# A change to a kernel

A Trainium2 kernel in raw Bass for eight cores. Each change is traced through the code before it is run; then its result is given, and at the end why.

## The inputs

From the reference program:

~~~python
kernel_name = 'mk_adj_ffn_d2_adj_r2_12b235'
~~~

The reference program's inputs, by name, type and shape, before any split over the cores:

~~~text
x: float32 [2048, 128]
adj: int32 [2048, 2048]
L0_gnn_Wq: float32 [128, 128]
L0_gnn_bq: float32 [128]
L0_gnn_Wk: float32 [128, 128]
L0_gnn_bk: float32 [128]
L0_gnn_Wv: float32 [128, 128]
L0_gnn_bv: float32 [128]
L0_ffn_router_w: float32 [8, 128]
L0_ffn_w1: float32 [8, 128, 128]
L0_ffn_b1: float32 [8, 128]
L0_ffn_w2: float32 [8, 128, 128]
L0_ffn_b2: float32 [8, 128]
L1_gnn_W: float32 [128, 128]
L1_gnn_a: float32 [256, 1]
L1_ffn_Wg: float32 [128, 8]
L1_ffn_bg: float32 [8]
L1_ffn_bias: float32 [8]
L1_ffn_W1: float32 [8, 128, 256]
L1_ffn_b1: float32 [8, 256]
L1_ffn_W2: float32 [8, 256, 128]
L1_ffn_b2: float32 [8, 128]
~~~

## The kernel

This version passes the check below. Parts that the changes do not touch are left out, as marked.

~~~python
import numpy as np
import concourse.bass as bass
from concourse import mybir
from contextlib import ExitStack
P = 128
N = 2048
D = 128
TILES = N // P
GROUP = 4
GROUPS = TILES // GROUP
PAIR = 2
GW = GROUP * P
CHUNKS = N // GW
EXPERTS = 8
WSCALE = 64.0
MASKED = -9.0e15
# ... lines 17 to 25 stand in the diff
    ctx = ExitStack()
    with ctx:
        def sb(name, shape, dt=f32):
            return ctx.enter_context(nc.sbuf_tensor(name, shape, dt))
        def sem(name):
            return ctx.enter_context(nc.semaphore(name))
# ... lines 32 to 42 left out
        pT = sb("pT", [P, 2, TILES, PAIR * P])
# ... lines 44 to 48 left out
        oT = sb("oT", [P, GW])
# ... lines 50 to 53 left out
        ident = sb("ident", [P, P])
# ... lines 55 to 64 left out
        w2a = sb("w2a", [P, EXPERTS, D])
        w1b_raw = sb("w1b_raw", [P, EXPERTS * 2 * D])
        w1b = sb("w1b", [P, 2, EXPERTS * 2 * D], f16)
        w2b = sb("w2b", [P, EXPERTS * 2 * D])
        bq = sb("bq", [P, 1])
        bqs = sb("bqs", [P, 1])
        bk = sb("bk", [P, 1])
# ... lines 72 to 78 stand in the diff
        acol = sb("acol", [P, 2])
        wT = raw[:, 12 * D:13 * D]
        w_acol = sb("w_acol", [P, 2])
        w_arep = sb("w_arep", [P, P])
        wa_col = sb("wa_col", [P, 2, 1], f16)
# ... lines 84 to 92 left out
        gates = sb("gates", [P, TILES, EXPERTS])
        gate_slot = sb("gate_slot", [P, GROUP, EXPERTS])
        gt = {n: sb(f"gt_{n}", [P, GROUP, EXPERTS])
              for n in ("logit", "w1", "first", "rest", "w2", "second")}
        gm = {n: sb(f"gm_{n}", [P, GROUP]) for n in ("max", "at1", "max2", "at2", "sum", "e2", "gate1", "gate2")}
        cT = sb("cT", [EXPERTS, GW])
# ... lines 99 to 105 stand in the diff
        rest_loaded = sem("rest_loaded")
        late_w_loaded = sem("late_w_loaded")
        w1b_hi, w1b_lo = sem("w1b_hi"), sem("w1b_lo")
        split_hi = sem("split_hi")
        split_lo = sem("split_lo")
        bias_made = sem("bias_made")
# ... lines 112 to 115 left out
        def held(eng, *waits):
            for s, n in waits:
                need(eng, s, n)
        class NormChain:
            def __init__(self, name):
                self.stats = sb(f"{name}_stats", [P, GROUP, 6])
# ... lines 122 to 132 stand in the diff
                self.lo_done = sem(f"{name}_lo_done")
        SPLIT3 = ((0, 0), (1, 0), (0, 1))
        pre = NormChain("pre")
        post = NormChain("post")
        att_neg = post.xn
        def norm_stats(dve, ch, i, g, *ready, tiles=GROUP):
            held(dve, (ch.aggregated, GROUP * i), *ready)
            for u in range(tiles):
                dve.bn_stats(ch.stats[:, u, :], x[:, GROUP * g + u, :]).then_inc(ch.stats_done, 1)
            held(dve, (ch.stats_done, GROUP * i + tiles),
                 (ch.centred, GROUP * i), (ch.var_done, i))
            for u in range(tiles):
                dve.bn_aggr(ch.mv[:, u, :], ch.stats[:, u, :]).then_inc(ch.aggregated, 1)
        def norm_rstd(gp, ch, i, tiles=GROUP):
            held(gp, (ch.aggregated, GROUP * i + tiles), (ch.rstd_done, i))
            gp.tensor_scalar(ch.var[:, 0:tiles], ch.mv[:, 0:tiles, 1], EPS, None, ALU.add).then_inc(ch.var_done, 1)
            held(gp, (ch.var_done, i + 1), (ch.centred, GROUP * i))
            gp.tensor_tensor(ch.rstd[:, 0:tiles], ch.var[:, 0:tiles], minus_half[:, 0:tiles], ALU.pow).then_inc(ch.rstd_done, 1)
        def norm_centre_dve(dve, ch, i, g, tiles=GROUP):
            held(dve, (ch.rstd_done, i + 1), (ch.turned, i))
# ... lines 153 to 158 stand in the diff
                mm = pe.transpose(bank[b][:, u * P:(u + 1) * P], ch.xn[:, u, :], ident[:, :])
            mm.then_inc(ch.turned, 1)
        def norm_hi(act, ch, i, g, b, tiles=GROUP):
            held(act, (ch.turned, i + 1))
            act.activation(xT[:, g, 0, 0:tiles * P], bank[b][:, 0:tiles * P], ACT.Copy).then_inc(ch.hi_done, 1)
        def norm_lo(dve, ch, i, g, b, tiles=GROUP):
            held(dve, (ch.hi_done, i + 1))
            cols = slice(0, tiles * P)
            dve.tensor_tensor(xT[:, g, 1, cols], bank[b][:, cols], xT[:, g, 0, cols], ALU.subtract)\
               .then_inc(ch.lo_done, 1)
# ... lines 169 to 171 left out
        q_ready, k_ready, v_ready = sem("q_ready"), sem("k_ready"), sem("v_ready")
        q_float, k_float = sem("q_float"), sem("k_float")
        q_hi, k_hi = sem("q_hi"), sem("k_hi")
        q_lo, k_lo, v_done = sem("q_lo"), sem("k_lo"), sem("v_done")
        v_hi, v_lo = sem("v_hi"), sem("v_lo")
        QSCALE = float(D) ** -0.5
        QKV_BANKS = ((0, 1, 2), (3, 6, 7))
        def tiles_in(g):
            return range(GROUP * g, GROUP * g + GROUP)
        def first_stats_dve(dve, g):
            dve.wait_ge(x_loaded[g], 16)
            for n in tiles_in(g):
                dve.bn_stats(first["stats"][:, n, :], x[:, n, :]).then_inc(post.stats_done, 1)
# ... lines 185 to 187 left out
        def first_rstd_gp(gp, g):
            mine = slice(GROUP * g, GROUP * (g + 1))
# ... lines 190 to 193 left out
            gp.tensor_tensor(first["rstd"][:, mine], first["var"][:, mine], minus_half[:, :], ALU.pow)\
# ... lines 195 to 200 left out
                dve.tensor_scalar(first_xn[g % 2][:, n % GROUP, :], x[:, n, :], first["mv"][:, n, 0:1],
                                  first["rstd"][:, n:n + 1], ALU.subtract, ALU.mult).then_inc(post.centred, 1)
        def first_turn_pe(pe, g):
# ... lines 204 to 206 left out
            for u in range(GROUP):
                mm = pe.transpose(bank[4 + g % 2][:, u * P:(u + 1) * P], first_xn[g % 2][:, u, :], ident[:, :])
# ... lines 209 to 339 left out
        def spill(eng, who, A, g, u, quarters=range(QUARTERS)):
            n, pair = GROUP * g + u, 2 * g + u // 2
            for q in quarters:
                src = bank[4 + q % 2][:, :].rearrange("p (j i) -> p j i", i=P)
                keys, rows = slice(4 * q, 4 * q + 4), slice((u % 2) * P, (u % 2 + 1) * P)
# ... lines 345 to 358 left out
        def values_pe(pe, A, pair, w, part, parts):
# ... lines 360 to 362 left out
            for j in range(part * step, part * step + step):
                for n, (s, t) in enumerate(SPLIT3):
                    mm = pe.matmul(bank[6 + w][:, 0:PAIR * P], v16[:, j, s, :], pT16[:, w, j, t, :],
# ... lines 366 to 372 left out
        def turn_back_pe(pe, A, pair, w):
            held(pe, (A.s["out_copied"], pair + 1))
            for t in range(PAIR):
                mm = pe.transpose(bank[6 + w][:, t * P:(t + 1) * P],
                                  oT[:, (PAIR * w + t) * P:(PAIR * w + t + 1) * P], ident[:, :])
            mm.then_inc(A.s["out_turned"], 1)
        def pair_x(pair):
            return x[:, bass.ts(pair, PAIR), :]
        def elu_act(act, A, pair, w):
            held(act, (A.s["out_turned"], pair + 1), (A.s["inverted"], PAIR * (pair + 1)), (A.s["x_done"], pair - 1))
            for t in range(PAIR):
                turned, share = bank[6 + w][:, t * P:(t + 1) * P], rinv_of(PAIR * pair + t)
                act.activation(att[:, PAIR * w + t, :], turned, ACT.Relu, scale=share)
                act.activation(att_neg[:, PAIR * w + t, :], turned, ACT.Exp, scale=share).then_inc(A.s["normed"], 1)
        def elu_dve(dve, A, pair, w):
            held(dve, (A.s["normed"], PAIR * (pair + 1)))
            mine = slice(PAIR * w, PAIR * w + PAIR)
            dve.scalar_tensor_tensor(pair_x(pair), att_neg[:, mine, :], 1.0, pair_x(pair), ALU.min, ALU.add)\
               .then_inc(A.s["added"], 1)
            held(dve, (A.s["added"], pair + 1))
            dve.scalar_tensor_tensor(pair_x(pair), att[:, mine, :], -1.0, pair_x(pair), ALU.add, ALU.add)\
               .then_inc(A.s["x_done"], 1)
# ... lines 395 to 400 stand in the diff
            gw = (g0, g1)[layer]
            for u in range(tiles):
                for n, (s, t) in enumerate(SPLIT3):
                    mm = pe.matmul(bank[b][:, u * EXPERTS:(u + 1) * EXPERTS],
                                   xT[:, g, s, u * P:(u + 1) * P], gw[:, t, :], start=n == 0, stop=n == 2)
            mm.then_inc(logits_ready, 1)
        def wide(t, tiles):
            return t[:, 0:tiles].unsqueeze(2).broadcast_to([P, tiles, EXPERTS])
        def gate_dve(dve, layer, i, g, b, k, tiles=GROUP):
# ... lines 410 to 412 left out
            def after(steps, *others):
                held(dve, (gate_step, GATE_STEPS * i + steps), *others)
# ... lines 415 to 461 left out
            elif k == 14:
                after(13)
                ins = dve.tensor_tensor(M["gate2"], M["e2"], M["gate1"], ALU.mult)
            elif k == 15:
                after(13)
                ins = dve.tensor_tensor(T["first"], T["first"], wide(gm["gate1"], tiles), ALU.mult)
            elif k == 16:
# ... lines 469 to 510 stand in the diff
            held(pe, (pre.lo_done, i + 1), (fired, m + 1 - HIDDEN_BANKS))
            for n, (s, t) in enumerate(SPLIT3):
                mm = pe.matmul(bank[b][:, :], w1a[:, s, e, :], xT[:, g, t, :], start=n == 0, stop=n == 2)
            mm.then_inc(hidden, 1)
        def fire_act(act, g, e):
            m = EXPERTS * g + e
# ... lines 517 to 566 stand in the diff
        def w_a_dve(dve):
            dve.wait_ge(w_a_ready, 1)
            dve.tensor_copy(w_acol[:, :], bank[6][:, 0:2]).then_inc(w_a_copied, 1)
            dve.wait_ge(w_a_copied, 1)
            dve.tensor_scalar(w_arep[:, :], ident[:, :], 0.0, w_acol[:, 1:2], ALU.mult, ALU.add).then_inc(w_a_rep, 1)
        def b_pe(pe, g):
            held(pe, (post.lo_done, GROUPS + g + 1))
            for n, (s, t) in enumerate(SPLIT3):
                mm = pe.matmul(bank[6][:, :], wa_rep[:, s, :], xT[:, g, t, :], start=n == 0, stop=n == 2)
            mm.then_inc(b_ready, 1)
# ... lines 577 to 582 left out
        def wh_pe(pe, g):
            held(pe, (a_done, 1), (b_done, 2 * (g + 1)))
            for u in range(GROUP):
                for n, (s, t) in enumerate(SPLIT3):
                    mm = pe.matmul(bank[6][:, u * P:(u + 1) * P], xT[:, g, s, u * P:(u + 1) * P],
                                   wa[:, t, :], start=n == 0, stop=n == 2)
            mm.then_inc(wh_ready, 1)
# ... lines 590 to 593 left out
        def a_pe(pe):
            held(pe, (b_done, 2))
            for u in range(OWN):
                for n, (s, t) in enumerate(SPLIT3):
                    mm = pe.matmul(bank[6][:, u:u + 1], xT[:, 0, s, u * P:(u + 1) * P], wa_col[:, t, :],
# ... lines 599 to 621 left out
        FIRST_BANK, PRE_BANK, POST_BANK = 3, 7, 6
# ... lines 623 to 625 left out
        def attention_pe(pe):
# ... lines 627 to 634 left out
            for g in range(GROUPS):
                last = g == GROUPS - 1
# ... lines 637 to 657 left out
            values_pe(pe, A, pairs - 1, 1, 1, 4)
            hidden_pe(pe, 0, 0, 2)
# ... lines 660 to 673 stand in the diff
                last = g == GROUPS - 1
                for u in range(GROUP):
                    pair, w, there = before(g, u, 2)
                    if not (last and u + 1 >= GROUP):
# ... lines 678 to 684 left out
                    if last and u == GROUP - 1:
                        norm_lo(dve, pre, i, 0, FIRST_BANK)
                    spill(dve, "dve", A, g, u, (2, 3))
# ... lines 688 to 704 stand in the diff
            split_act(act, early_splits[LOADED:])
            for g in range(GROUPS):
                last = g == GROUPS - 1
                for u in range(GROUP):
# ... lines 709 to 719 left out
                    if last and u == 0:
                        act.wait_ge(late_w_loaded, 32)
                        act.activation(w1b[:, 0, :], w1b_raw[:, :], ACT.Copy, scale=WSCALE).then_inc(w1b_hi, 1)
            pairs = TILES // PAIR
            out_act(act, A, pairs - 2, 0)
            for e in range(3):
# ... lines 726 to 739 stand in the diff
        def post_at(g):
            return POST_AT_LAST if g == LAST else POST_AT
        def experts_pe(pe, g):
            for e in range(EXPERTS + 1):
                if g < LAST and e == PRE_AT["turn"]:
# ... lines 745 to 760 stand in the diff
            norm_turn(pe, post, GROUPS + j, POST_BANK, (at[0].s["normed"], TILES), (wh_done, j))
        def post_pe(pe, j, e, when):
            if e == when["turn"]:
                post_turn_pe(pe, j)
            if e == when["b"]:
# ... lines 766 to 768 left out
            if e == when["wh"]:
                wh_pe(pe, j)
        def experts_act(act, g):
# ... lines 772 to 781 stand in the diff
                if g > 0:
                    post_act(act, g - 1, e, post_at(g))
                if e + AHEAD < EXPERTS and not begun(g, e + AHEAD):
                    fire_act(act, g, e + AHEAD)
                elif g < LAST and EXPERTS <= e + AHEAD < EXPERTS + AHEAD:
                    fire_act(act, g + 1, e + AHEAD - EXPERTS)
        LATE_ELU_AT = 3
        LATE_PAIRS = (TILES // PAIR - 2, TILES // PAIR - 1)
        def post_act(act, j, e, when):
            if e == when["hi"]:
                norm_hi(act, post, GROUPS + j, j, POST_BANK)
            if e == when["b"]:
                b_act(act, j)
            if j == 0 and e == when["a"]:
                a_act(act)
# ... lines 797 to 824 stand in the diff
                    dve.scalar_tensor_tensor(w1b[:, 1, half], w1b_raw[:, half], WSCALE, w1b[:, 0, half],
                                             ALU.mult, ALU.subtract).then_inc(w1b_lo, 1)
                if g == 0 and e == LATE_ELU_AT + 1:
# ... lines 828 to 833 left out
        own = {k: sem(f"own_{k}") for k in (
# ... lines 835 to 837 left out
        OWN_W = OWN * P
        OWN_OUT_BANKS = 3
        OWN_BIAS_BANK = 6
        I1 = GROUPS
        FRONT, BACK = range(CHUNKS - 1), range(CHUNKS - 1, CHUNKS)
        OWN_STEPS = [(u, q) for part in (FRONT, BACK) for u in range(OWN) for q in part]
        TURN_BANKS = (0, 1, 5)
        OUT_BANKS = ((2, 3), (4, 7))
# ... lines 846 to 923 left out
        def own_values_pe(pe, part, u):
            chunks = (FRONT, BACK)[part]
            held(pe, (wh_done, chunks.stop))
            for q in chunks:
                held(pe, own_spilled(OWN_STEPS.index((u, q))))
                for t in tiles_in(q):
                    mm = pe.matmul(bank[OUT_BANKS[part][u]][:, 0:D], pT[:, 0, t, u * P:(u + 1) * P], v[:, t, :],
# ... lines 931 to 952 left out
        def own_hidden_pe(pe, e):
            b = e % 3
            held(pe, (pre.lo_done, I1 + 1), (own["fired"], 2 * (e - 2)))
            for k in range(2):
                for n, (s, t) in enumerate(SPLIT3):
                    mm = pe.matmul(bank[b][:, k * OWN_W:(k + 1) * OWN_W], w1b[:, s, (2 * e + k) * P:(2 * e + k + 1) * P],
                                   xT[:, 0, t, 0:OWN_W], start=n == 0, stop=n == 2)
                mm.then_inc(own["hidden"], 1)
        def own_fire_act(act, e):
            for k in range(2):
                m = 2 * e + k
                held(act, (own["hidden"], 2 * (e + 1)))
                act.activation(own_hid[m], bank[e % 3][:, k * OWN_W:(k + 1) * OWN_W], ACT.Relu,
                               bias=b1b[:, m:m + 1], scale=1.0 / WSCALE).then_inc(own["fired"], 1)
        def own_mix_pe(pe, e):
            b = 3 + e % OWN_OUT_BANKS
            held(pe, (own["fired"], 2 * (e + 1)), (own["weighed_in"], OWN * (e + 1 - OWN_OUT_BANKS)))
            for u in range(OWN):
                for k in range(2):
                    m = 2 * e + k
                    mm = pe.matmul(bank[b][:, u * P:(u + 1) * P], own_hid[m][:, u * P:(u + 1) * P],
                                   w2b[:, m * D:(m + 1) * D], start=k == 0, stop=k == 1)
# ... lines 975 to 981 stand in the diff
                   .then_inc(own["weighed_in"], 1)
        block = ctx.enter_context(nc.Block())
        @block.sync
        def _(sp):
            for t in range(GROUPS):
                sp.dma_start(x[:, GROUP * t:GROUP * t + GROUP, :],
                             a["x"][GW * t:GW * (t + 1), :].rearrange("(u p) d -> p u d", p=P)).then_inc(x_loaded[t], 16)
            A = at[0]
            adj_load(sp, A, 0, 0)
            adj_load(sp, A, 0, 1)
# ... lines 992 to 1000 stand in the diff
                adj_load(sp, A, n // GROUP, n % GROUP)
            sp.dma_start(w1b_raw[:, :], a["w1b"]).then_inc(late_w_loaded, 16)
            sp.dma_start(w2b[:, :], a["w2b"]).then_inc(late_w_loaded, 16)
            sp.wait_ge(own["weighed_in"], OWN * EXPERTS)
            stored = sem("stored")
            sp.dma_start(out.rearrange("(u p) d -> p u d", p=P), x[:, 0:OWN, :]).then_inc(stored, 16)
            sp.wait_ge(stored, 16)
        @block.gpsimd
        def _(gp):
            gp.memset(minus_half[:, :], -0.5).then_inc(consts_made, 1)
            gp.memset(ident[:, :], 0.0).then_inc(consts_made, 1)
            for e in range(EXPERTS):
# ... lines 1013 to 1020 stand in the diff
            q_lo_gp(gp, 0)
            for g in range(1, GROUPS):
# ... lines 1023 to 1027 left out
            for g in range(GROUPS):
                v_lo_gp(gp, g)
# ... lines 1030 to 1052 stand in the diff
        def _(act):
            for dst, name in ((w_raw, "wqkv"), (bq[:, :], "bq"), (bk[:, :], "bk")):
                act.dma_start(dst, a[name]).then_inc(qkv_w_loaded, 16)
# ... lines 1056 to 1064 left out
            for g in range(GROUPS):
                v_hi_act(act, g)
            attention_act(act)
            for g in range(GROUPS):
                experts_act(act, g)
            for u in range(OWN):
                own_exp_act(act, 0, u)
            norm_hi(act, post, GROUPS + LAST, LAST, POST_BANK)
            own_spill(act, "act", 2)
            b_act(act, LAST)
# ... lines 1075 to 1083 left out
                own_elu_act(act, u)
            norm_hi(act, pre, I1, 0, PRE_BANK, tiles=OWN)
# ... lines 1086 to 1092 stand in the diff
            first_turn_pe(pe, 0)
            first_turn_pe(pe, 1)
# ... lines 1095 to 1097 left out
                if g + 2 < GROUPS:
                    first_turn_pe(pe, g + 2)
            attention_pe(pe)
            for g in range(GROUPS):
                experts_pe(pe, g)
            for c in range(2):
                own_turn_pe(pe, c)
            post_turn_pe(pe, LAST)
            own_turn_pe(pe, 2)
            b_pe(pe, LAST)
# ... lines 1108 to 1116 left out
            norm_turn(pe, pre, I1, PRE_BANK, (own["normed"], OWN), tiles=OWN)
            gates_pe(pe, 1, I1, 0, PRE_BANK, tiles=OWN)
            pe.wait_ge(w1b_lo, 2)
            for e in range(3):
# ... lines 1121 to 1129 stand in the diff
        @block.vector
        def _(dve):
# ... lines 1132 to 1137 left out
            dve.tensor_scalar(bqs[:, :], bq[:, :], QSCALE, None, ALU.mult).then_inc(bias_made, 1)
# ... lines 1139 to 1148 left out
                    mask_dve(dve, at[0], 0, g)
                v_dve(dve, g)
# ... lines 1151 to 1159 stand in the diff
            own_scores_dve(dve, LAST)
            own_max_dve(dve, 1)
# ... lines 1162 to 1171 left out
            norm_stats(dve, pre, I1, 0, (own["x_done"], OWN), tiles=OWN)
            norm_centre_dve(dve, pre, I1, 0, tiles=OWN)
            norm_lo(dve, pre, I1, 0, PRE_BANK, tiles=OWN)
            for k in range(GATE_STEPS + 1):
# ... lines 1176 to 1183 stand in the diff
    from concourse import mybir
    import concourse.bacc as bacc
# ... lines 1186 to 1210 left out
    n, rows = i["x"].shape[0], i["x"].shape[0] // CORES
# ... lines 1212 to 1225 left out
~~~

## The check

Each version is built for the chip and then run in the instruction-level simulator with its race detector on. The run must end, and the outputs must be finite and agree with the reference within bounds. A version can fail by a data race, a semaphore race, a deadlock, NaN or inf, wrong values, a read of memory that it has not written, or a refusal by the build. The simulator fills memory that was never written with NaN and refuses most reads of bytes that still belong to an earlier tile. The race detector takes semaphore waits and drains, with what follows from them, as order. Queue order serves between TensorE's matmuls and transposes, except in the row-tile case below; on another engine it does not order a compute instruction's write after an earlier compute instruction's read, whatever the distance. It also counts as data races, when nothing orders them, two engines on one PSUM bank and 32-partition quadrant, reads included; two matmuls from different row tiles of one tiling mode into one bank and quadrant; and two Pool instructions in which different Q7 cores both read or both write the same 16 partitions, the cores being counted from each operand's start partition. A wait on an engine's compute instruction covers its earlier compute instructions. Most reads of SBUF or PSUM bytes last written under another tensor's name are refused, padding included.

## Change 1, to the kernel above

~~~diff
--- before.py
+++ after.py
@@ -17,9 +17,11 @@
 SLOPE = 0.2
 EPS = 1e-5
 H_RING = 8
+QUAD = 32
+TERMS = 3
+TALL = QUAD * TERMS
 OWN = 2
 CORES = TILES // OWN
-Y_RING = 4
 def two_layer_graph_moe(nc, a, out):
     f32, f16, bf16, i32 = mybir.dt.float32, mybir.dt.float16, mybir.dt.bfloat16, mybir.dt.int32
     ALU, ACT, AX = mybir.AluOpType, mybir.ActivationFunctionType, mybir.AxisListType
@@ -72,7 +74,14 @@
         bvb = sb("bvb", [P, D])
         b1a = sb("b1a", [P, EXPERTS])
         b1b = sb("b1b", [P, 2 * EXPERTS])
-        b2a = sb("b2a", [EXPERTS, D])
+        b2a = sb("b2a", [TALL, D])
+        b2_split = sb("b2_split", [TALL, 2, D], f16)
+        ident16 = sb("ident16", [P, P], f16)
+        pick_row = sb("pick_row", [TALL, EXPERTS])
+        pick = sb("pick", [TALL, EXPERTS, P], f16)
+        gate_terms = sb("gate_terms", [P, GROUP, TALL], f16)
+        gate_rest = sb("gate_rest", [P, GROUP, EXPERTS])
+        gate_rows = sb("gate_rows", [TALL, 2, GW], f16)
         b2b = sb("b2b", [EXPERTS, D])
         gbias = sb("gbias", [P, EXPERTS])
         gbias2 = sb("gbias2", [P, EXPERTS])
@@ -99,7 +108,7 @@
         bank = [ctx.enter_context(nc.psum_tensor(f"bank{i}", [P, GW], f32)) for i in range(8)]
         def tiles_of(b):
             return bank[b][:, :].rearrange("p (u d) -> p u d", d=D)
-        consts_made = sem("consts_made")
+        consts_made, terms_made = sem("consts_made"), sem("terms_made")
         x_loaded = [sem(f"x_loaded{g}") for g in range(GROUPS)]
         qkv_w_loaded = sem("qkv_w_loaded")
         w1a_loaded = sem("w1a_loaded")
@@ -122,11 +131,13 @@
                 self.mv = sb(f"{name}_mv", [P, GROUP, 2])
                 self.var = sb(f"{name}_var", [P, GROUP])
                 self.rstd = sb(f"{name}_rstd", [P, GROUP])
+                self.neg = sb(f"{name}_neg", [P, GROUP])
                 self.xn = sb(f"{name}_xn", [P, GROUP, D])
                 self.stats_done = sem(f"{name}_stats_done")
                 self.aggregated = sem(f"{name}_aggregated")
                 self.var_done = sem(f"{name}_var_done")
                 self.rstd_done = sem(f"{name}_rstd_done")
+                self.negated = sem(f"{name}_negated")
                 self.centred = sem(f"{name}_centred")
                 self.turned = sem(f"{name}_turned")
                 self.hi_done = sem(f"{name}_hi_done")
@@ -153,6 +164,14 @@
             for u in range(tiles):
                 dve.tensor_scalar(ch.xn[:, u, :], x[:, GROUP * g + u, :], ch.mv[:, u, 0:1],
                                   ch.rstd[:, u:u + 1], ALU.subtract, ALU.mult).then_inc(ch.centred, 1)
+        def norm_centre_gp(gp, ch, i, j, g):
+            held(gp, (ch.rstd_done, i + 1), (ch.negated, j + 1), (ch.turned, i), (skip_added, g if ch is pre else 0))
+            for u in range(GROUP):
+                gp.tensor_scalar(ch.xn[:, u, :], x[:, GROUP * g + u, :], ch.neg[:, u:u + 1],
+                                 ch.rstd[:, u:u + 1], ALU.add, ALU.mult).then_inc(ch.centred, 1)
+        def norm_neg_gp(gp, ch, i, j):
+            held(gp, (ch.aggregated, GROUP * (i + 1)), (ch.centred, GROUP * i))
+            gp.tensor_scalar(ch.neg[:, :], ch.mv[:, :, 0], -1.0, None, ALU.mult).then_inc(ch.negated, 1)
         def norm_turn(pe, ch, i, b, *bank_free, tiles=GROUP):
             held(pe, (ch.centred, GROUP * i + tiles), *bank_free)
             for u in range(tiles):
@@ -395,6 +414,9 @@
         logits_ready, gate_step, gate_exp = sem("logits_ready"), sem("gate_step"), sem("gate_exp")
         ct_ready, ct_copied, b2_ready, b2_added = sem("ct_ready"), sem("ct_copied"), sem("b2_ready"), sem("b2_added")
         gates_kept, skip_added = sem("gates_kept"), sem("skip_added")
+        gate_cut, terms_turned, rows_copied = sem("gate_cut"), sem("terms_turned"), sem("rows_copied")
+        spread, out_added, b2_hi, b2_lo = sem("spread"), sem("out_added"), sem("b2_hi"), sem("b2_lo")
+        TERMS_STEPS = 4
         GATE_STEPS = 18
         def gates_pe(pe, layer, i, g, b, tiles=GROUP):
             held(pe, (pre.lo_done, i + 1))
@@ -469,42 +491,71 @@
                 after(15)
                 ins = dve.tensor_tensor(T["second"], T["second"], wide(gm["gate2"], tiles), ALU.mult)
             elif k == 17:
-                after(17, (ct_ready, i))
+                after(17, (gate_cut, TERMS_STEPS * min(i, GROUPS)))
                 ins = dve.tensor_tensor(gate_slot[:, 0:tiles, :], T["first"], T["second"], ALU.add)
             else:
-                after(18, (gates_kept, i))
+                after(18)
                 dve.tensor_copy(gates[:, GROUP * g:GROUP * g + tiles, :], gate_slot[:, 0:tiles, :]).then_inc(gates_kept, 1)
                 return
             ins.then_inc(gate_step, 1)
         def gate_exp_gp(gp, i, tiles=GROUP):
             held(gp, (gate_step, GATE_STEPS * i + 8))
             gp.tensor_tensor(gm["e2"][:, 0:tiles], euler[:, 0:tiles], gm["max2"][:, 0:tiles], ALU.pow).then_inc(gate_exp, 1)
-        def bias2_turn_pe(pe, i, b, tiles=GROUP):
-            held(pe, (gate_step, GATE_STEPS * (i + 1)), (b2_added, i))
+        def gate_term(k):
+            return gate_terms[:, :, QUAD * k:QUAD * k + EXPERTS]
+        def gate_cut_dve(dve, i):
+            held(dve, (gate_step, GATE_STEPS * (i + 1)), (terms_turned, i), (terms_made, 1))
+            dve.tensor_copy(gate_term(0), gate_slot[:, :, :]).then_inc(gate_cut, 1)
+            held(dve, (gate_cut, TERMS_STEPS * i + 1))
+            dve.tensor_tensor(gate_rest[:, :, :], gate_slot[:, :, :], gate_term(0), ALU.subtract).then_inc(gate_cut, 1)
+            held(dve, (gate_cut, TERMS_STEPS * i + 2))
+            dve.tensor_copy(gate_term(1), gate_rest[:, :, :]).then_inc(gate_cut, 1)
+            held(dve, (gate_cut, TERMS_STEPS * i + 3))
+            dve.tensor_tensor(gate_term(2), gate_rest[:, :, :], gate_term(1), ALU.subtract).then_inc(gate_cut, 1)
+        def terms_bank(b):
+            return bank[b][0:TALL, 0:GW // 2].bitcast(f16)
+        def terms_turn_pe(pe, i, b):
+            held(pe, (gate_cut, TERMS_STEPS * (i + 1)), (terms_made, 6))
+            for u in range(GROUP):
+                mm = pe.transpose(terms_bank(b)[:, u * P:(u + 1) * P], gate_terms[:, u, :], ident16[:, :])
+            mm.then_inc(terms_turned, 1)
+        def rows_act(act, i, b):
+            held(act, (terms_turned, i + 1), (spread, EXPERTS * (i - 1)), (mixed_in, EXPERTS * (i - 2) + 1))
+            act.activation(gate_rows[:, i % 2, :], terms_bank(b), ACT.Copy).then_inc(rows_copied, 1)
+        def b2_split_act(act):
+            held(act, (rest_loaded, 160))
+            act.activation(b2_split[:, 0, :], b2a[:, :], ACT.Copy).then_inc(b2_hi, 1)
+        def b2_split_dve(dve):
+            held(dve, (b2_hi, 1))
+            dve.tensor_tensor(b2_split[:, 1, :], b2a[:, :], b2_split[:, 0, :], ALU.subtract).then_inc(b2_lo, 1)
+        def bias2_turn_pe(pe, b, tiles):
+            held(pe, (gate_step, GATE_STEPS * (GROUPS + 1)))
             for u in range(tiles):
                 mm = pe.transpose(bank[b][0:EXPERTS, u * P:(u + 1) * P], gate_slot[:, u, :], ident[:, :])
             mm.then_inc(ct_ready, 1)
-        def bias2_act(act, i, b, tiles=GROUP):
-            held(act, (ct_ready, i + 1), (b2_ready, i))
+        def bias2_act(act, b, tiles):
+            held(act, (ct_ready, 1))
             act.activation(cT[:, 0:tiles * P], bank[b][0:EXPERTS, 0:tiles * P], ACT.Copy).then_inc(ct_copied, 1)
-        def bias2_pe(pe, layer, i, b, tiles=GROUP):
-            held(pe, (ct_copied, i + 1))
+        def bias2_pe(pe, b, tiles):
+            held(pe, (ct_copied, 1))
             for u in range(tiles):
-                mm = pe.matmul(bank[b][:, u * P:(u + 1) * P], cT[:, u * P:(u + 1) * P],
-                               (b2a, b2b)[layer][:, :], start=True, stop=True)
+                mm = pe.matmul(bank[b][:, u * P:(u + 1) * P], cT[:, u * P:(u + 1) * P], b2b[:, :],
+                               start=True, stop=True)
             mm.then_inc(b2_ready, 1)
         def skip_gp(gp, i, g):
             held(gp, (pre.centred, GROUP * (i + 1)))
             gp.tensor_tensor(x[:, bass.ts(g, GROUP), :], x[:, bass.ts(g, GROUP), :], pre.xn[:, :, :], ALU.add)\
                .then_inc(skip_added, 1)
-        def bias2_dve(dve, i, g, b, *x_ready, tiles=GROUP):
-            held(dve, (b2_ready, i + 1), *x_ready, (skip_added, min(i, GROUPS - 1) + 1))
-            mine = x[:, GROUP * g:GROUP * g + tiles, :]
+        def bias2_dve(dve, b, tiles, *x_ready):
+            held(dve, (b2_ready, 1), *x_ready)
+            mine = x[:, 0:tiles, :]
             dve.tensor_tensor(mine, mine, tiles_of(b)[:, 0:tiles, :], ALU.add)\
                .then_inc(b2_added, 1)
         hid = [hid_ring[:, r, :] for r in range(H_RING)]
-        hidden, fired, mixed_in, added = sem("hidden"), sem("fired"), sem("mixed_in"), sem("added")
-        HIDDEN_BANKS, OUTPUT_BANKS = 2, 3
+        hidden, fired, mixed_in = sem("hidden"), sem("fired"), sem("mixed_in")
+        weighed = sem("weighed")
+        HIDDEN_BANKS = 2
+        SPREAD_BANKS, OUT_OF_GROUP = (2, 4), (5, 3, 5, 3)
         def hidden_pe(pe, i, g, e):
             m = EXPERTS * g + e
             b = e % HIDDEN_BANKS
@@ -517,50 +568,40 @@
             held(act, (hidden, m + 1), (mixed_in, m + 1 - H_RING))
             act.activation(hid[e % H_RING], bank[e % HIDDEN_BANKS][:, :], ACT.Gelu, bias=b1a[:, e:e + 1],
                            scale=1.0 / WSCALE).then_inc(fired, 1)
-        def output_bank(e):
-            return HIDDEN_BANKS + e % OUTPUT_BANKS
-        def bank_before(e):
-            if e >= OUTPUT_BANKS:
-                return e - OUTPUT_BANKS
-            return max(o for o in range(EXPERTS) if output_bank(o) == output_bank(e)) - EXPERTS
+        def spread_pe(pe, g, e):
+            m = EXPERTS * g + e
+            held(pe, (rows_copied, g + 1), (weighed, m - 1))
+            pe.matmul(bank[SPREAD_BANKS[e % 2]][:, :], pick[:, e, :], gate_rows[:, g % 2, :], start=True, stop=True)\
+              .then_inc(spread, 1)
+        def weigh_dve(dve, g, e):
+            m = EXPERTS * g + e
+            held(dve, (fired, m + 1), (spread, m + 1))
+            dve.tensor_tensor(hid[e % H_RING], hid[e % H_RING], bank[SPREAD_BANKS[e % 2]][:, :], ALU.mult)\
+               .then_inc(weighed, 1)
         def mix_pe(pe, g, e):
-            b, m, before_m = output_bank(e), EXPERTS * g + e, EXPERTS * g + bank_before(e)
-            held(pe, (fired, m + 1),
-                 (weighed, before_m + 1),
-                 (b2_added, 1 if g == 0 and b == FIRST_BANK else 0))
+            m, out_bank = EXPERTS * g + e, bank[OUT_OF_GROUP[g]]
+            if e == 0:
+                held(pe, (rows_copied, g + 1), (b2_lo, 1), (out_added, g - 1))
+                for u in range(GROUP):
+                    for k in range(2):
+                        pe.matmul(out_bank[:, u * P:(u + 1) * P], gate_rows[:, g % 2, u * P:(u + 1) * P],
+                                  b2_split[:, k, :], start=u == 0 and k == 0, stop=False)
+            held(pe, (weighed, m + 1))
             for u in range(GROUP):
                 mine = slice(u * P, (u + 1) * P)
-                mm = pe.matmul(bank[b][:, mine], hid[e % H_RING][:, mine], w2a[:, e, :], start=True, stop=True)
+                mm = pe.matmul(out_bank[:, mine], hid[e % H_RING][:, mine], w2a[:, e, :], start=False,
+                               stop=e == EXPERTS - 1)
             mm.then_inc(mixed_in, 1)
-        weighed = sem("weighed")
-        weighed_y = [pT[:, 1, 2 * r:2 * r + 2, :].rearrange("p t (h d) -> p (t h) d", d=D) for r in range(Y_RING)]
-        bias_y = pT[:, 1, 2 * Y_RING:2 * Y_RING + 2, :].rearrange("p t (h d) -> p (t h) d", d=D)
-        bias_copied = sem("bias_copied")
-        def weigh_dve(dve, g, e):
-            held(dve, (mixed_in, EXPERTS * g + e + 1), (gates_kept, g + 1),
-                 (added, GROUP * (EXPERTS * g + e + 1 - Y_RING)))
-            dve.tensor_tensor(weighed_y[e % Y_RING], tiles_of(output_bank(e)),
-                              gates[:, bass.ts(g, GROUP), e:e + 1].broadcast_to([P, GROUP, D]), ALU.mult)\
-               .then_inc(weighed, 1)
-        def add_gp(gp, g, e):
-            held(gp, (weighed, EXPERTS * g + e + 1), (added, GROUP * (EXPERTS * g + e)),
-                 (b2_added, g + 1 if (g == 0) or e >= BIAS_AT + 3 else g),
-                 (skip_added, g + 1))
+        def out_dve(dve, g):
+            held(dve, (mixed_in, EXPERTS * (g + 1)), (skip_added, g + 1))
             mine = x[:, bass.ts(g, GROUP), :]
-            gp.tensor_tensor(mine, mine, weighed_y[e % Y_RING], ALU.add).then_inc(added, GROUP)
-        def bias2_copy_act(act, g, b):
-            held(act, (b2_ready, g + 1), (b2_added, g))
-            act.activation(bias_y, tiles_of(b), ACT.Copy).then_inc(bias_copied, 1)
-        def bias2_gp(gp, g, e):
-            held(gp, (bias_copied, g), (added, GROUP * (EXPERTS * g + e)))
-            mine = x[:, bass.ts(g, GROUP), :]
-            gp.tensor_tensor(mine, mine, bias_y, ALU.add).then_inc(b2_added, 1)
+            dve.tensor_tensor(mine, mine, tiles_of(OUT_OF_GROUP[g]), ALU.add).then_inc(out_added, 1)
         wh_ready, wh_done = sem("wh_ready"), sem("wh_done")
         b_ready, b_done, a_ready, a_done = sem("b_ready"), sem("b_done"), sem("a_ready"), sem("a_done")
         w_a_ready, w_a_copied, w_a_rep = sem("w_a_ready"), sem("w_a_copied"), sem("w_a_rep")
         def w_a_pe(pe):
             pe.wait_ge(w1a_loaded, 80)
-            pe.wait_ge(rest_loaded, 128)
+            pe.wait_ge(rest_loaded, 160)
             pe.wait_ge(q_float, GROUPS)
             pe.wait_ge(k_float, GROUPS)
             pe.matmul(bank[6][:, 0:2], wT, acol[:, :], start=True, stop=True).then_inc(w_a_ready, 1)
@@ -660,14 +701,14 @@
             values_pe(pe, A, pairs - 1, 1, 2, 4)
             values_pe(pe, A, pairs - 1, 1, 3, 4)
             hidden_pe(pe, 0, 0, 3)
-            bias2_turn_pe(pe, i, FIRST_BANK)
+            terms_turn_pe(pe, i, FIRST_BANK)
             turn_back_pe(pe, A, pairs - 1, 1)
-            bias2_pe(pe, 0, i, FIRST_BANK)
+            spread_pe(pe, 0, 0)
         def attention_dve(dve):
             A, i = at[0], 0
             masked_max0(dve, A, 0, 0)
             w_a_dve(dve)
-            dve.wait_ge(rest_loaded, 128)
+            dve.wait_ge(rest_loaded, 160)
             dve.tensor_tensor(gbias[:, :], gbias[:, :], gbias2[:, :], ALU.add).then_inc(bias_made, 1)
             dve.wait_ge(bias_made, 2)
             for g in range(GROUPS):
@@ -688,17 +729,17 @@
                     if g == 0 and u == 0:
                         split_dve(dve, early_splits[1:LOADED], 1)
                     if g == 0 and u == 1:
+                        b2_split_dve(dve)
                         split_dve(dve, early_splits[LOADED:], LOADED)
                     if last and u == 1:
                         norm_stats(dve, pre, i, 0, (A.s["x_done"], PAIR))
-                    if last and u == 2:
-                        norm_centre_dve(dve, pre, i, 0)
-            for k in range(GATE_STEPS + 1):
+            for k in range(GATE_STEPS):
                 gate_dve(dve, 0, i, 0, FIRST_BANK, k)
-            bias2_dve(dve, i, 0, FIRST_BANK)
+            gate_cut_dve(dve, 0)
         def attention_act(act):
             A, i = at[0], 0
             exp_act(act, A, 0, 0)
+            b2_split_act(act)
             act.wait_ge(w1a_loaded, 80)
             split_act(act, early_splits[1:LOADED])
             act.wait_ge(w_a_rep, 1)
@@ -726,14 +767,12 @@
                 fire_act(act, 0, e)
             out_act(act, A, pairs - 1, 1)
             fire_act(act, 0, 3)
-            bias2_act(act, i, FIRST_BANK)
-        BIAS_AT = 2
-        BIAS_BANK = 5
+            rows_act(act, i, FIRST_BANK)
         AHEAD = 2
         LAST = GROUPS - 1
-        PRE_AT = {"stats": 0, "rstd": 1, "centre": 2, "skip": 3, "turn": 4, "hi": 4, "lo": 4, "gates": 6}
-        POST_AT = {"stats": 1, "rstd": 2, "centre": 3, "turn": 5, "hi": 5, "lo": 5, "b": 7, "a": 8, "wh": 8}
-        POST_AT_LAST = {"stats": 1, "rstd": 2, "centre": 3, "turn": 5, "hi": 5, "lo": 5, "b": 7, "wh": 8}
+        PRE_AT = {"stats": 0, "turn": 2, "hi": 2, "lo": 2, "gates": 3, "rows": 7}
+        POST_AT = {"stats": 1, "turn": 4, "hi": 4, "lo": 4, "b": 6, "a": 7, "wh": 7}
+        POST_AT_LAST = {"stats": 1, "turn": 4, "hi": 4, "lo": 4, "b": 6, "wh": 7}
         SCORES_AT_LAST = {4: 0, 6: 1, 8: 2}
         def begun(g, e):
             return g == 0 and e < 4
@@ -745,16 +784,18 @@
                     norm_turn(pe, pre, g + 1, PRE_BANK, (at[0].s["normed"], TILES))
                 if g < LAST and e == PRE_AT["gates"]:
                     gates_pe(pe, 0, g + 1, g + 1, PRE_BANK)
-                if g > 0 and e == BIAS_AT:
-                    bias2_turn_pe(pe, g, BIAS_BANK)
-                if g > 0 and e == BIAS_AT + 1:
-                    bias2_pe(pe, 0, g, BIAS_BANK)
+                if g < LAST and e == PRE_AT["rows"]:
+                    terms_turn_pe(pe, g + 1, PRE_BANK)
                 if g > 0:
                     post_pe(pe, g - 1, e, post_at(g))
                 if e + AHEAD < EXPERTS and not begun(g, e + AHEAD):
                     hidden_pe(pe, g, g, e + AHEAD)
                 elif g < LAST and EXPERTS <= e + AHEAD < EXPERTS + AHEAD:
                     hidden_pe(pe, g + 1, g + 1, e + AHEAD - EXPERTS)
+                if e + 1 < EXPERTS:
+                    spread_pe(pe, g, e + 1)
+                elif e + 1 == EXPERTS and g < LAST:
+                    spread_pe(pe, g + 1, 0)
                 if e < EXPERTS:
                     mix_pe(pe, g, e)
         def post_turn_pe(pe, j):
@@ -772,10 +813,8 @@
             for e in range(EXPERTS + 1):
                 if g < LAST and e == PRE_AT["hi"]:
                     norm_hi(act, pre, g + 1, g + 1, PRE_BANK)
-                if g > 0 and e == BIAS_AT:
-                    bias2_act(act, g, BIAS_BANK)
-                if g > 0 and e == BIAS_AT + 2:
-                    bias2_copy_act(act, g, BIAS_BANK)
+                if g < LAST and e == PRE_AT["rows"]:
+                    rows_act(act, g + 1, PRE_BANK)
                 if g == 0 and e == LATE_ELU_AT:
                     for pair in LATE_PAIRS:
                         elu_act(act, at[0], pair, pair % 2)
@@ -797,28 +836,28 @@
             if e == when["wh"]:
                 wh_act(act, j)
         def post_stats_dve(dve, j):
-            norm_stats(dve, post, GROUPS + j, j, (added, GROUP * EXPERTS * (j + 1)))
+            norm_stats(dve, post, GROUPS + j, j, (out_added, j + 1))
         def post_dve(dve, j, e, when):
             if e == when["stats"]:
                 post_stats_dve(dve, j)
-            if e == when["centre"]:
-                norm_centre_dve(dve, post, GROUPS + j, j)
             if e == when["lo"]:
                 norm_lo(dve, post, GROUPS + j, j, POST_BANK)
         def experts_dve(dve, g):
-            steps_at = {6: range(0, 7), 7: range(7, 14), 8: range(14, GATE_STEPS + 1)}
+            steps_at = {3: range(0, 6), 4: range(6, 12), 5: range(12, GATE_STEPS)}
             for e in range(EXPERTS + 1):
                 if e < EXPERTS:
                     weigh_dve(dve, g, e)
+                if g > 0 and e == 0:
+                    out_dve(dve, g - 1)
                 if g < LAST:
                     if e == PRE_AT["stats"]:
                         norm_stats(dve, pre, g + 1, g + 1, (at[0].s["x_done"], PAIR * (g + 2)))
-                    if e == PRE_AT["centre"]:
-                        norm_centre_dve(dve, pre, g + 1, g + 1)
                     if e == PRE_AT["lo"]:
                         norm_lo(dve, pre, g + 1, g + 1, PRE_BANK)
                     for k in steps_at.get(e, ()):
                         gate_dve(dve, 0, g + 1, g + 1, PRE_BANK, k)
+                    if e == 6:
+                        gate_cut_dve(dve, g + 1)
                 if g == 0 and e in (1, 3):
                     half = slice((e // 2) * EXPERTS * D, (e // 2 + 1) * EXPERTS * D)
                     dve.wait_ge(w1b_hi, 1)
@@ -975,7 +1014,7 @@
             mm.then_inc(own["mixed_in"], 1)
         def own_add_dve(dve, e):
             held(dve, (own["mixed_in"], e + 1), (own["weighed_in"], OWN * e),
-                 *(((gates_kept, I1 + 1),) if e == 0 else ()))
+                 *(((gates_kept, 1),) if e == 0 else ()))
             for u in range(OWN):
                 dve.scalar_tensor_tensor(x[:, u, :], bank[3 + e % OWN_OUT_BANKS][:, u * P:(u + 1) * P],
                                          gates[:, u, e:e + 1], x[:, u, :], ALU.mult, ALU.add)\
@@ -992,9 +1031,12 @@
             for dst, name in ((g_raw[:, 0, :], "router"), (g_raw[:, 1, :], "wg"), (wa_raw, "wa"), (wT, "wT"),
                               (w1a_raw, "w1a")):
                 sp.dma_start(dst, a[name]).then_inc(w1a_loaded, 16)
-            for dst, name in ((w2a[:, :, :], "w2a"), (b1a[:, :], "b1a"), (b1b[:, :], "b1b"), (b2a[:, :], "b2a"),
+            for dst, name in ((w2a[:, :, :], "w2a"), (b1a[:, :], "b1a"), (b1b[:, :], "b1b"),
                               (b2b[:, :], "b2b"), (acol[:, :], "acol")):
                 sp.dma_start(dst, a[name]).then_inc(rest_loaded, 16)
+            sp.wait_ge(terms_made, 2)
+            for k in range(TERMS):
+                sp.dma_start(b2a[QUAD * k:QUAD * k + EXPERTS, :], a["b2a"]).then_inc(rest_loaded, 16)
             for dst, name in ((gbias[:, :], "bg"), (gbias2[:, :], "gate_bias")):
                 sp.dma_start(dst, a[name].partition_broadcast(P)).then_inc(rest_loaded, 16)
             for n in range(2, TILES):
@@ -1013,8 +1055,20 @@
                 gp.memset(order[:, :, e], float(EXPERTS - e)).then_inc(consts_made, 1)
             gp.memset(euler[:, :], float(np.float32(np.e))).then_inc(consts_made, 1)
             gp.wait_ge(consts_made, 3 + EXPERTS)
+            gp.memset(gate_terms[:, :, :], 0.0).then_inc(terms_made, 1)
+            gp.memset(b2a[:, :], 0.0).then_inc(terms_made, 1)
             gp.affine_select(out=ident[:, :], in_=ident[:, :], compare_op=ALU.not_equal, fill=1.0, base=0,
                              pattern=[[-1, P]], channel_multiplier=1).then_inc(consts_made, 1)
+            gp.wait_ge(consts_made, 4 + EXPERTS)
+            gp.tensor_copy(ident16[:, :], ident[:, :]).then_inc(terms_made, 1)
+            gp.tensor_tensor(pick_row[:, :], ident[0:TALL, 0:EXPERTS], ident[0:TALL, QUAD:QUAD + EXPERTS], ALU.add)\
+              .then_inc(terms_made, 1)
+            gp.wait_ge(terms_made, 4)
+            gp.tensor_tensor(pick_row[:, :], pick_row[:, :], ident[0:TALL, 2 * QUAD:2 * QUAD + EXPERTS], ALU.add)\
+              .then_inc(terms_made, 1)
+            gp.wait_ge(terms_made, 5)
+            gp.tensor_copy(pick[:, :, :], pick_row[:, :].unsqueeze(2).broadcast_to([TALL, EXPERTS, P]))\
+              .then_inc(terms_made, 1)
             for g in range(GROUPS):
                 first_rstd_gp(gp, g)
             k_lo_gp(gp, 0)
@@ -1030,23 +1084,26 @@
             mask_gp(gp, A, 0, 3)
             for n in range(GROUP, TILES):
                 mask_gp(gp, A, n // GROUP, n % GROUP)
+            norm_neg_gp(gp, pre, 0, 0)
             norm_rstd(gp, pre, 0)
+            norm_centre_gp(gp, pre, 0, 0, 0)
             skip_gp(gp, 0, 0)
             gate_exp_gp(gp, 0)
             for g in range(GROUPS):
-                for e in range(EXPERTS):
-                    if g < LAST and e == PRE_AT["rstd"]:
-                        norm_rstd(gp, pre, g + 1)
-                    if g > 0 and e == post_at(g)["rstd"]:
-                        norm_rstd(gp, post, GROUPS + g - 1)
-                    if g < LAST and e == PRE_AT["skip"]:
-                        skip_gp(gp, g + 1, g + 1)
-                    if g > 0 and e == BIAS_AT + 3:
-                        bias2_gp(gp, g, e)
-                    if g < LAST and e == 7:
-                        gate_exp_gp(gp, g + 1)
-                    add_gp(gp, g, e)
+                if g < LAST:
+                    norm_neg_gp(gp, pre, g + 1, g + 1)
+                    norm_rstd(gp, pre, g + 1)
+                    norm_centre_gp(gp, pre, g + 1, g + 1, g + 1)
+                    skip_gp(gp, g + 1, g + 1)
+                if g > 0:
+                    norm_neg_gp(gp, post, GROUPS + g - 1, g - 1)
+                    norm_rstd(gp, post, GROUPS + g - 1)
+                    norm_centre_gp(gp, post, GROUPS + g - 1, g - 1, g - 1)
+                if g < LAST:
+                    gate_exp_gp(gp, g + 1)
+            norm_neg_gp(gp, post, GROUPS + LAST, LAST)
             norm_rstd(gp, post, 2 * GROUPS - 1)
+            norm_centre_gp(gp, post, GROUPS + LAST, LAST, LAST)
             norm_rstd(gp, pre, I1, tiles=OWN)
             gate_exp_gp(gp, I1, tiles=OWN)
         @block.scalar
@@ -1086,7 +1143,7 @@
             for e in range(EXPERTS):
                 own_fire_act(act, e)
                 if e == 2:
-                    bias2_act(act, I1, OWN_BIAS_BANK, tiles=OWN)
+                    bias2_act(act, OWN_BIAS_BANK, OWN)
         @block.tensor
         def _(pe):
             pe.wait_ge(consts_made, 4 + EXPERTS)
@@ -1121,9 +1178,9 @@
                 own_hidden_pe(pe, e)
             for e in range(EXPERTS):
                 if e == 1:
-                    bias2_turn_pe(pe, I1, OWN_BIAS_BANK, tiles=OWN)
+                    bias2_turn_pe(pe, OWN_BIAS_BANK, OWN)
                 if e == 3:
-                    bias2_pe(pe, 1, I1, OWN_BIAS_BANK, tiles=OWN)
+                    bias2_pe(pe, OWN_BIAS_BANK, OWN)
                 own_mix_pe(pe, e)
                 if e + 3 < EXPERTS:
                     own_hidden_pe(pe, e + 3)
@@ -1151,9 +1208,9 @@
             attention_dve(dve)
             for g in range(GROUPS):
                 experts_dve(dve, g)
+            out_dve(dve, LAST)
+            post_stats_dve(dve, LAST)
             own_max_dve(dve, 0)
-            post_stats_dve(dve, LAST)
-            norm_centre_dve(dve, post, GROUPS + LAST, LAST)
             own_spill(dve, "dve", 0)
             norm_lo(dve, post, GROUPS + LAST, LAST, POST_BANK)
             own_spill(dve, "dve", 1)
@@ -1176,8 +1233,8 @@
                 gate_dve(dve, 1, I1, 0, PRE_BANK, k, tiles=OWN)
             for e in range(EXPERTS):
                 if e == 4:
-                    bias2_dve(dve, I1, 0, OWN_BIAS_BANK, (own["weighed_in"], OWN * e), tiles=OWN)
-                    dve.wait_ge(b2_added, I1 + 1)
+                    bias2_dve(dve, OWN_BIAS_BANK, OWN, (own["weighed_in"], OWN * e))
+                    dve.wait_ge(b2_added, 1)
                 own_add_dve(dve, e)
 def kernel(**inputs):
     import numpy as np
~~~

### Trace

**Step 1, the hunks in order.**
- Constants: `Y_RING` goes; `QUAD`=32, `TERMS`=3, `TALL`=96 arrive.
- Buffers: `b2a` becomes [96,128]; new `b2_split`, `ident16`, `pick_row`, `pick`, `gate_terms`, `gate_rest`, `gate_rows`.
- Semaphores: `terms_made`, `negated`, `gate_cut`, `terms_turned`, `rows_copied`, `spread`, `out_added`, `b2_hi`, `b2_lo`.
- NormChain: `neg`; the centring moves to GpSimd (`norm_centre_gp`, `norm_neg_gp`).
- Gates: `gate_cut_dve`, `terms_turn_pe` and `rows_act` replace the layer-0 bias path; `gates_kept` is now only for the own layer.
- Experts: `spread_pe` (banks 2, 4), `weigh_dve` on the hidden ring, `mix_pe` accumulating in bank 5 or 3, `out_dve`.
- `rest_loaded` 128 becomes 160.
- Schedules: `PRE_AT` turn/hi/lo 4 becomes 2, gates 6 becomes 3, rows 7; the `POST_AT` tables also move earlier.
- Block bodies: SP loads `b2a` three times, GpSimd builds the pick constants, and the DVE tail is reordered.

**Step 2, load counts.** The list keeps five DMAs, then three for `b2a`, then two for the biases: 10 × 16 = 160, as all three printed waits ask. The three row blocks start at 0, 32 and 64. `sp.wait_ge(terms_made, 2)` puts the b2a memset first, and GpSimd reaches that memset after only `consts_made` 11 (1+1+8+1). No SP load is needed for it, so no cycle arises there.

**Step 3, pick constants.** `ident16` waits for `consts_made` 12. The increments run: memsets 1, 2; `ident16` 3; `pick_row` 4; second add 5; `pick` 6. Each later read has its wait (4, then 5), and all operands start at partition 0. Row r of `pick[:, e, :]` is 1 for r in {e, 32+e, 64+e}, so a spread sums the three terms of gate e over 128 partitions. The unused columns of `gate_terms` are zero from the memset. Values are right.

**Step 4, the 16-bit transpose into PSUM.** `bank[b][0:TALL, 0:GW // 2].bitcast(f16)` is 512 f16 columns. Each transpose writes 128 of them from byte 256u, aligned and even in number. The Trainium skill's PSUM page says such pairs land at their own addresses, and that transposes write the input dtype. ACT reads f16 from PSUM and writes SBUF, which is legal.

**Step 5, the accumulation in `mix_pe`.** Only u=0, k=0 has `start`; it clears the bits of the whole bank. For u=1..3 the k=0 matmul finds clear bits and overwrites; k=1 and experts 0 to 6 add. Does another start hit that bank meanwhile? Group 0 uses 5, group 1 uses 3, hidden uses 0 and 1, spread 2 and 4, pre 7, post 6. None does. Reuse of bank 5 by group 2 waits `(out_added, g - 1)` = 1, which is group 0's evacuation.

**Step 6, banks inherited from attention.** Banks 4 and 5 were last read by the spills. `rows_copied` 1 follows `gate_cut` 4 on DVE, which is issued after the last DVE spill, and follows ACT's own earlier instructions. `spread_pe` and `mix_pe` both wait for `rows_copied`, which closes those banks.

**Step 7, gate buffers.** Step 17 of trip i waits `gate_cut` 4i: 4 at i=1, 16 at i=4. Term 0 waits `terms_turned` i. `bias2_turn_pe` wants 18·5 = 90, and five trips of 18 give 90. `gates_kept` reaches 1, as `own_add_dve` asks.

**Step 8, the GpSimd centring.** Is `mv` overwritten while `neg` still reads it? `norm_stats` waits `(ch.centred, GROUP * i)`, and the centring waits `negated`, so that read is over. `pre.xn` is held by `(skip_added, g)` and `turned`. Post's `xn` is `att_neg`; the DVE stats of group 0 come after the late `elu_dve`, and `aggregated` covers it. Ordered.

**Step 9, the moved schedule in group 0.** Moving "turn" and "hi" from 4 to 2 must be set against `LATE_ELU_AT = 3`, which the diff leaves alone. PE at g=0, e=2 issues `norm_turn(pe, pre, g + 1, PRE_BANK, (at[0].s["normed"], TILES))`, so it waits for `normed` ≥ 16. Who makes 16? `elu_act` adds two per pair, so all eight pairs are needed. The tail of `attention_act` after its loop is printed: `out_act` for pair 6, fires 0 to 2, `out_act` for pair 7, fire 3, `rows_act`. No elu is among them. Pairs 6 and 7 are `LATE_PAIRS`, issued by ACT only under `if g == 0 and e == LATE_ELU_AT`. Before that, `normed` is at most 12.

**Step 10, ACT's order at g=0.** At e=0 and e=1 fires 2 and 3 are already begun, so ACT goes on. At e=2 the first test, `e == PRE_AT["hi"]`, is true: `norm_hi(act, pre, 1, 1, PRE_BANK)` holds for `(ch.turned, 2)`. That count comes only from the PE turn of step 9, which is held at `normed` 16. ACT cannot reach e=3, where pairs 6 and 7 would bring `normed` to 16.

**Step 11, is there a way out?** ACT runs its stream in order, so the elu cannot pass `norm_hi`. `pre.turned` gets one increment per `norm_turn`; trip 0 gave 1. PE stands at the turn before its hidden, spread and mix of e=2, so nothing later helps. Before the change hi stood at e=4, after the elu at e=3, and the same waits could be met. DVE stops too: its `norm_lo` at e=2 needs `hi_done` 2.

**Step 12, weighing.** The constants and buffer orders hold on the printed lines. The wait cycle PE (`normed` 16) → ACT elu at e=3 → ACT `norm_hi` at e=2 → PE `turned` 2 holds on every schedule and comes before any output is stored. The forecast is a deadlock in the first expert group.

Verdict before the run: it deadlocks (chance of passing: 2 in 100).

### Result

The version deadlocked.

~~~text
DeadlockException: Deadlock detected!
simulate(): machine quiescent with 17 timeline(s) still parked — deadlock:
  Core 0: ACT waits for PE, PE waits for ACT.
  Core 0: ACT is stuck at I-735 (Activation, kernel.py:182): pre_turned (Sem121) is 1 and must be >= 2. PE I-2206 (Matmult, kernel.py:178) would add 1, but comes 3 instructions after I-2203, where PE is stuck; 3 more instructions would add to it.
  Core 0: PE is stuck at I-2203 (Matmult, kernel.py:178): att0_normed (Sem161) is 12 and must be >= 16. ACT I-742 (Activation, kernel.py:405) would add 1, bu
~~~

## Why change 1 failed

Another version passed the same check. Against the failing version (the hunks that bear on the fault; 8 others are left out):

~~~diff
--- before.py
+++ after.py
@@ -824,7 +832,7 @@
                     fire_act(act, g, e + AHEAD)
                 elif g < LAST and EXPERTS <= e + AHEAD < EXPERTS + AHEAD:
                     fire_act(act, g + 1, e + AHEAD - EXPERTS)
-        LATE_ELU_AT = 3
+        LATE_ELU_AT = 1
         LATE_PAIRS = (TILES // PAIR - 2, TILES // PAIR - 1)
         def post_act(act, j, e, when):
             if e == when["hi"]:
~~~

In-order ACT and PE streams wait on each other in expert group 0. At `e` = 2 PE issues `norm_turn(pe, pre, g + 1, PRE_BANK, (at[0].s["normed"], TILES))` and needs `normed` ≥ 16. Each `elu_act` adds two, so the six pairs before the `LATE_PAIRS` give 12, the value printed. Pairs 6 and 7 are issued by ACT only at `e == LATE_ELU_AT`, which is 3. But at `e` = 2 ACT has already reached `norm_hi`, where `held(act, (ch.turned, i + 1))` with `i` = 1 needs `pre_turned` ≥ 2. The add that brings it to 2 is PE I-2206, the last of four transposes, three after the parked I-2203. ACT is parked at I-735, and the elu I-742 lies behind it.

The change moved "turn" and "hi" from 4 to 2 and left `LATE_ELU_AT = 3`. With both at 4, the same waits stood after the late elu, which protected them.

`LATE_ELU_AT = 1` puts the elu of pairs 6 and 7 before `norm_hi` on ACT, so `normed` reaches 16 first. That cures the cycle. The code and the message settle the order. On a chip (not run) the waits would also never be met: the Trainium skill's page on debugging hangs names an unsatisfiable set of semaphore waits as a usual cause.

The trace in hindsight. The forecast was right. Steps 9 to 11 decided it, and the message repeats the cycle: `normed` 12 against 16, `pre_turned` 1 against 2, PE parked at the turn and ACT at `norm_hi`. Recounted: six pairs times two is 12, eight times two is 16; 10 × 16 = 160; five trips of 18 are 90. Step 9's "at most 12" rested on left-out attention lines, and the message now confirms it. Step 5's "None does" also covers banks used by own-layer lines that are left out. The deadlock comes before later groups run, so it does not settle steps 5 and 7 there.

To carry over. When a schedule constant moves a wait earlier on one engine's in-order stream, check every instruction that supplies the awaited count and is scheduled by a separate constant: here `LATE_ELU_AT` had to stay below `PRE_AT["turn"]` and `PRE_AT["hi"]`.
